# A change to a kernel

A Trainium2 kernel in raw Bass. Each change is traced through the code before it is run; then its result is given, and at the end why.

## The inputs

From the reference program:

~~~python
kernel_name = 'mk_xattn_ffn_d2_seqx_r8_34f4f8'
~~~

The reference program's inputs, by name, type and shape:

~~~text
x: float32 [64, 64, 256]
ctx_2048: float32 [64, 64, 256]
L0_xattn_w_in: float32 [192, 64]
L0_xattn_b_in: float32 [192]
L0_xattn_w_out: float32 [64, 64]
L0_xattn_b_out: float32 [64]
L0_xattn_w_ct: float32 [64, 64]
L0_xattn_b_ct: float32 [64]
L0_ffn_weight: float32 [256, 256]
L0_ffn_scale: float32 [256]
L1_xattn_Wq: float32 [64, 64]
L1_xattn_bq: float32 [64]
L1_xattn_Wk: float32 [64, 64]
L1_xattn_bk: float32 [64]
L1_xattn_Wv: float32 [64, 64]
L1_xattn_bv: float32 [64]
L1_xattn_Wo: float32 [64, 64]
L1_xattn_bo: float32 [64]
L1_ffn_w_up_q: int32 [1024, 256]
L1_ffn_w_up_scale: float32 [1024, 4]
L1_ffn_b_up: float32 [1024]
L1_ffn_w_up_lora_a: float32 [256, 16]
L1_ffn_w_up_lora_b: float32 [16, 1024]
L1_ffn_w_down_q: int32 [256, 1024]
L1_ffn_w_down_scale: float32 [256, 16]
L1_ffn_b_down: float32 [256]
L1_ffn_w_down_lora_a: float32 [1024, 16]
L1_ffn_w_down_lora_b: float32 [16, 256]
~~~

## The kernel

This version passes the check below. Parts that the changes do not touch are left out, as marked.

~~~python
import concourse.bass as bass
from concourse import mybir
from contextlib import ExitStack
BATCH = 64
CH = 64
T = 256
HEADS = 8
HD = CH // HEADS
BAND = 64
FF = 1024
RANK = 16
QBLOCK = 64
P = 128
PAIRS = BATCH // 2
HPP = 2 * HEADS
PARTS = 3
# ... lines 17 to 23 left out
RING = 3
FFN_BLOCKS = 8
# ... lines 26 to 30 left out
FIRST_CHUNK, SECOND_CHUNK = 6, 16
SCORE_BANKS = 3
AHEAD = 3
# ... lines 34 to 39 stand in the diff
    return (i + t // ring, t % ring)
def num(r, ring=RING):
    return r[0] * ring + r[1]
# ... lines 43 to 50 stand in the diff
    jobs = [j for j in JOBS[bank] if layer == 0 or j[0] != "mix"]
    place = [j[0] for j in jobs].index(name)
    r = at(pair, -jobs[place][1])
    if isinstance(r[0], int):
        if not active(pair):
# ... lines 56 to 58 left out
    before = sum(0 <= q + d < PAIRS for q in range(-AHEAD, FIRST_FULL) for _, d in jobs)
    return num(r) * len(jobs) + (before - FIRST_FULL * len(jobs) + place)
def build(nc, a, out):
# ... lines 62 to 70 left out
    stack = ExitStack()
    with stack:
        def sb(name, shape, dt=fp32):
            return stack.enter_context(nc.sbuf_tensor(name, shape, dt))
        def sem(name):
            return stack.enter_context(nc.semaphore(name))
        X = sb("X", [P, PAIRS, T])
        ident = sb("ident", [P, P])
# ... lines 79 to 86 stand in the diff
        ffn_w = sb("ffn_w", [P, FFN_BLOCKS, 512])
        up_w = ffn_w[:, 0:FFN_BLOCKS // 2, :].rearrange("p (b n) c -> p b (n c)", b=2)
        down_w = ffn_w[:, FFN_BLOCKS // 2:FFN_BLOCKS, :].rearrange("p n (k t) -> p (n k) t", t=T)
# ... lines 90 to 98 left out
        Qs = sb("Qs", [P, RING, HPP, T], bf16)
        Ks = sb("Ks", [P, RING, HPP, T], bf16)
        probs = sb("probs", [P, 8, 2 * T])
# ... lines 102 to 112 stand in the diff
        max_rows = sb("max_rows", [PARTS * HPP, 2, P], bf16)
        heads_sb = sb("heads_sb", [P, 2 * T])
# ... lines 115 to 122 stand in the diff
        ff0_xn = [probs[:, 2 + n // 2, n % 2 * T:(n % 2 + 1) * T] for n in range(FF0_RING)]
        junk = probs[:, 4, :].rearrange("p (a t) -> p a t", a=2)
        xT = (Ks[:, 0:2, :, :].rearrange("p a h t -> p (a h t)").bitcast(fp32)[:, 0:4 * T * 2]
# ... lines 126 to 133 left out
        bank = [stack.enter_context(nc.psum_tensor(f"bank{n}", [P, 512], fp32)) for n in range(8)]
        exp_bank, pv_bank = bank[2:4], bank[4]
        score_bank = [bank[0], bank[1], bank[5]]
        job_bank = {"A": bank[6], "B": bank[7]}
# ... lines 138 to 155 left out
        prep_read = sem("prep_read")
# ... lines 157 to 163 left out
        ln_std = sem("ln_std")
        ln_ready = sem("ln_ready")
# ... lines 166 to 173 stand in the diff
        f_xT = sem("f_xT")
        f_xTs = sem("f_xTs")
# ... lines 176 to 198 left out
        PREP_BLOCKS = FFN_BLOCKS
        PREP_BANKS = bank[2:5]
# ... lines 201 to 223 left out
        def early(n, heads=range(HPP)):
# ... lines 225 to 229 left out
        TAIL = ((PAIRS - 1) // RING, (PAIRS - 1) % RING)
        TAIL_NORM = PAIRS - CHUNK
        def wait_job(e, s, l, b, name, pair, what):
            n = job_order(l, b, name, pair)
            if n is not None:
                e.wait_ge(s[f"{b}_{what}"], n + 1)
        def wait_bank(e, s, l, b, name, pair):
            n = job_order(l, b, name, pair)
            if not (isinstance(n, int) and n == 0):
                e.wait_ge(s[f"{b}_read"], n)
        def wait_some(e, s, value):
            if not (isinstance(value, int) and value <= 0):
                e.wait_ge(s, value)
        def wait_apart(e, *waits):
            for w, v in waits:
                if v is not None and not (isinstance(v, int) and v <= 0):
                    e.wait_ge(w, v)
                    if not isinstance(v, int):
                        e.sem_inc(passed, 1)
        def job_wait(s, l, b, name, pair, what):
            n = job_order(l, b, name, pair)
            return s[f"{b}_{what}"], None if n is None else n + 1
        block = stack.enter_context(nc.Block())
        def sync_attention(e, l):
            s = L[l]
            q_stack, k_stack = Qs[:, :, :, :].tensor, Ks[:, :, :, :].tensor
            def load_side(pair):
                if not active(pair):
                    return
                if l == 0:
                    wait_apart(e, (s["gated"], num(pair) - RING + 1))
                else:
                    wait_apart(e, job_wait(s, l, "A", "v", at(pair, -RING), "filled"))
                e.dma_start(side[:, pair[1], :], ctx_dram[num(pair)]).then_inc(s[f"side_in{pair[1]}"], 16)
            n, slot = PARTS * HD, HPP * T
            row = RING * slot
            def lay_out(pair):
                if not active(pair):
# ... lines 268 to 281 stand in the diff
                u = pair[1]
                first = u * slot
                e.wait_ge(s[f"q_in{u}"], (pair[0] + 1) * PARTS * 16)
                for i in range(1, PARTS):
                    e.dma_start(Qs[i * n:(i + 1) * n, u, :, :], Qs[0:n, u, :, :]).then_inc(s[f"stack_in{u}"], 16)
                e.wait_ge(s[f"k_in{u}"], (pair[0] + 1) * PARTS * 16)
# ... lines 288 to 313 left out
        def _(e):
# ... lines 315 to 327 left out
            e.wait_ge(L[0]["B_read"], JOBS_B)
            sync_attention(e, 1)
            with e.Fori(0, PAIRS // CHUNK) as c:
                e.wait_ge(g_upd, c * CHUNK + CHUNK)
                e.dma_start(out_dram[:, bass.ds(c * CHUNK, CHUNK), :],
                            X[:, bass.ds(c * CHUNK, CHUNK), :]).then_inc(stored, 16)
            e.wait_ge(stored, PAIRS // CHUNK * 16)
# ... lines 335 to 341 stand in the diff
                    return
                n = num(pair) * HPP + h
# ... lines 344 to 346 left out
                dst = bank_of(pair, h)
                if l == 0:
                    nc.tensor.matmul(dst[:, 0:2 * win], ident16[:, :], band16[:, :], start=True, stop=False)
                for blk in range(2):
                    last = nc.tensor.matmul(dst[:, blk * win:(blk + 1) * win],
# ... lines 352 to 355 left out
            def shifted_head(pair, h):
# ... lines 357 to 362 left out
                dst = exp_bank[h % 2]
                for blk in range(2):
                    last = nc.tensor.matmul(dst[:, blk * win:(blk + 1) * win],
# ... lines 366 to 369 left out
            def values_group(pair, g):
# ... lines 371 to 374 left out
                else:
                    e.wait_ge(s["exped"], num(pair) * HPP + 4 * g + 4)
                if g == 0:
                    wait_job(e, s, l, "A", "v", pair, "read")
                if g == 0:
                    wait_some(e, s["heads_out"], num(pair))
# ... lines 381 to 393 stand in the diff
                if not active(pair):
                    return
                wait()
# ... lines 397 to 402 stand in the diff
                src = side if l else xn
                wait_bank(e, s, l, "A", "v", pair)
                for blk in range(2):
                    last = nc.tensor.matmul(job_bank["A"][:, blk * P:(blk + 1) * P],
                                            src[:, pair[1], blk * P:(blk + 1) * P], w[:, WV, :],
                                            start=True, stop=True)
                last.then_inc(s["A_filled"], 1)
# ... lines 410 to 416 left out
            def turn_heads(pair):
# ... lines 418 to 421 left out
                for blk in range(2):
                    for seq in range(2):
                        last = nc.tensor.transpose(job_bank["A"][:, (2 * blk + seq) * P:(2 * blk + seq + 1) * P],
# ... lines 425 to 427 left out
            def turn_back(pair):
                if not active(pair):
                    return
                wait_bank(e, s, l, "B", "back", pair)
                wait_job(e, s, l, "A", "heads", pair, "read")
                for blk in range(2):
                    last = nc.tensor.transpose(job_bank["B"][:, blk * P:(blk + 1) * P],
                                               normed[:, pair[1], blk, :, :].rearrange("p a c -> p (a c)"), ident[:, :])
                last.then_inc(s["B_filled"], 1)
            tail = {0: lambda: values_group(TAIL, 3), 2: lambda: turn_heads(TAIL), 4: lambda: turn_back(TAIL),
# ... lines 438 to 456 stand in the diff
                        turn_back(m1)
                    if h == 8:
                        project_v(p2)
                    if h == 10:
                        project("B", "out", m1, WO, mixed_in[:, :],
                                lambda: wait_job(e, s, l, "B", "back", m1, "read"))
# ... lines 463 to 469 stand in the diff
                    if h % 4 == VALUES_AT[l]:
                        values_group(m1 if h < 4 else r, (h // 4 - 1) % 4)
            def run(first):
                iterations(e, iteration, extra and (lambda n: extra(e, n)), last=False, first=first)
            return iteration, run, tail
        def tensor_prepare(e, n):
            if n not in PREP_JOBS:
                return
            for job in PREP_JOBS[n]:
                wait_some(e, prep_read, job - len(PREP_BANKS) + 1)
                dst = PREP_BANKS[job % len(PREP_BANKS)]
                if job < 4:
                    blk, half = job // 2, job % 2
                    last = nc.tensor.matmul(dst[:, :], lora_in[:, blk * P:(blk + 1) * P],
                                            lora_out[:, half * 512:(half + 1) * 512], start=True, stop=True)
                else:
                    for k in range(2):
                        hb = 2 * (job - 4) + k
                        last = nc.tensor.matmul(dst[:, k * T:(k + 1) * T],
                                                lora_in[:, T + hb * P:T + (hb + 1) * P],
                                                lora_out[:, FF:FF + T], start=True, stop=True)
                last.then_inc(prep_ps, 1)
            if n == -2:
# ... lines 493 to 500 stand in the diff
        def _(e):
            e.wait_ge(lora_loaded, 2 * 16)
            tensor_prepare(e, -AHEAD - 1)
            e.wait_ge(weights0_in, 2 * 16)
            _, run, tail = tensor_attention(e, 0, tensor_prepare)
            run(-AHEAD)
            def ff0(pair):
                n, u = num(pair, FF0_RING), pair[1]
                if active(pair, FF0_RING):
                    e.wait_ge(f_xn, n + 1)
                    wait_some(e, f_xTs, n - 1)
                    for blk in range(2):
                        last = nc.tensor.transpose(bank[u % 2][:, blk * P:(blk + 1) * P],
# ... lines 514 to 517 left out
                if active(late, FF0_RING):
                    e.wait_ge(f_xTs, n + 1)
                    wait_some(e, f_keep, n - 1 if ff0_early(late) else n - FF0_RING + 1)
                    for blk in range(2):
                        last = nc.tensor.matmul(ff0_bank(late)[:, 0:T], ff0_xT[u][:, blk * P:(blk + 1) * P],
# ... lines 523 to 560 left out
            def down_chunk(c, cu):
                e.wait_ge(g_relu, HB * c + HB)
                for j in range(CHUNK):
                    wait_some(e, g_upd, CHUNK * c + j - 1)
                    for hb in range(HB):
                        last = nc.tensor.matmul(bank[4 + j % 2][:, 0:T],
# ... lines 567 to 585 left out
        def scalar_attention(e, l, extra=None):
            s = L[l]
            b = att_b[l]
            win, start = win_of[l], start_of[l]
            def exp_head(pair, h):
                if not active(pair):
                    return
                n = num(pair) * HPP + h
                e.wait_ge(s["shifted"], n + 1)
                if h % 4 == 0:
# ... lines 596 to 624 stand in the diff
                wait_job(e, s, l, "A", "v", pair, "filled")
                wait_some(e, s["pv_done"], (num(pair) - RING + 1) * 4)
                wide = V[:, pair[1], :].rearrange("p (n c) -> p n c", c=V_STEP)[:, :, 0:4 * 32]
                nc.scalar.activation(wide.rearrange("p n (j c) -> p n j c", c=32)[:, :, :, 0:HD],
                                     job_bank["A"][:, 0:2 * P].rearrange("p (n j d) -> p n j d", j=4, d=HD),
                                     ACT.Copy).then_inc(s["A_read"], 1)
# ... lines 631 to 648 left out
            def relu(pair):
                if not active(pair):
                    return
                wait_job(e, s, l, "B", "out", pair, "filled")
                wait_some(e, s["gated"], num(pair))
                nc.scalar.activation(relu_out, job_bank["B"][:, 0:T], ACT.Relu,
                                     bias=out_bias[:, 0:1]).then_inc(s["B_read"], 1)
            tail = {1: lambda: heads_out(TAIL), 4: lambda: back_out(TAIL)}
            if l == 0:
                tail[6] = lambda: relu(TAIL)
# ... lines 659 to 682 stand in the diff
                        relu(m1)
                    if h == 12:
                        max_out("A", p1, 0)
# ... lines 686 to 709 left out
        def scalar_prepare(e, n):
            scalar_loads(e, n)
            if n == -AHEAD:
                e.wait_ge(consts_in, CONSTS * 16)
                nc.scalar.activation(ident16[:, :], ident[:, :], ACT.Copy).then_inc(rounded, 1)
                nc.scalar.activation(band16[:, :], band_raw, ACT.Copy).then_inc(rounded, 1)
                e.wait_ge(cleared_q, 3)
            for job in PREP_JOBS.get(n, ()):
                e.wait_ge(prep_ps, job + 1)
                nc.scalar.activation(ffn_w[:, job, :], PREP_BANKS[job % 3][:, :], ACT.Copy).then_inc(prep_read, 1)
            if n == -2:
# ... lines 721 to 727 stand in the diff
            if n == TAIL_NORM + 1:
                e.wait_ge(ln_var, 3)
                scalar_sqrt(0, TAIL_NORM)
        @block.scalar
        def _(e):
            e.dma_start(lora_in, a["lora_in"]).then_inc(lora_loaded, 16)
            e.dma_start(lora_out, a["lora_out"]).then_inc(lora_loaded, 16)
            e.dma_start(att_w[1][:, :, :], a["att_w1"]).then_inc(weights1_in, 16)
            e.dma_start(att_b[1][:, :], a["att_b1"]).then_inc(weights1_in, 16)
# ... lines 737 to 745 left out
            _, run, tail = scalar_attention(e, 0, scalar_prepare)
# ... lines 747 to 878 left out
        def gain_clip(e, chunk, first, end):
            c, done = slice(first, end), 8 * chunk
# ... lines 881 to 884 left out
            nc.vector.tensor_tensor(tmp[:, 1, c], gain[:, c], tmp[:, 0, c], ALU.mult).then_inc(f_step, 1)
            e.wait_ge(f_step, done + 4)
            nc.vector.tensor_scalar(tmp[:, 1, c], tmp[:, 1, c], FFN_EPS, None, ALU.max).then_inc(f_step, 1)
            e.wait_ge(f_step, done + 5)
            nc.vector.reciprocal(tmp[:, 3, c], tmp[:, 1, c]).then_inc(f_step, 1)
            e.wait_ge(f_step, done + 6)
            nc.vector.tensor_scalar(tmp[:, 3, c], tmp[:, 3, c], MAX_NORM, 1.0, ALU.mult, ALU.min).then_inc(f_step, 1)
            e.wait_ge(f_step, done + 7)
# ... lines 893 to 899 stand in the diff
            if n in (0, 1) and h % 3 == 1 and h < 15:
                ff0_update(e, FIRST_CHUNK + 5 * n + h // 3)
# ... lines 902 to 914 left out
        def vector_apply(pair_value, dst, signal):
            nc.vector.tensor_scalar(dst, X[:, pair_value, :], mean[:, bass.ds(pair_value, 1)],
                                    rstd[:, bass.ds(pair_value, 1)], ALU.subtract, ALU.mult).then_inc(signal, 1)
        def vector_attention(e, l, extra=None, within=None):
            s = L[l]
            b = att_b[l]
            win = win_of[l]
            def apply(pair):
                if not active(pair):
                    return
# ... lines 925 to 931 stand in the diff
                    return
                if h % HEADS == 0:
                    wait_job(e, s, l, *(("A", "max0"), ("B", "max1"))[h // HEADS], at(pair, -RING), "filled")
                e.wait_ge(s["scored"], num(pair) * HPP + h + 1)
# ... lines 936 to 948 stand in the diff
                here = bass.ds(trip - 1, 1)
# ... lines 950 to 962 stand in the diff
                    return
                wait_job(e, s, l, "A", "heads", pair, "filled")
                turned = (job_bank["A"][:, :].rearrange("p (n c) -> p n c", c=32)[:, :, 0:2 * (HD + 1)]
# ... lines 966 to 972 stand in the diff
                    ALU.mult).then_inc(s["A_read"], 1)
            def update(pair):
                if not active(pair):
# ... lines 976 to 982 stand in the diff
                wait_job(e, s, l, "B", last, pair, "read")
                vector_stats(e, num(pair))
            tail = {3: lambda: normalise(TAIL), 8: lambda: update(TAIL)}
            def iteration(r):
                p1, p3, m1 = at(r, 1), at(r, AHEAD), at(r, -1)
                for h in range(HPP):
                    if within and isinstance(r[0], int):
                        within(e, num(r), h)
                    if h == 5:
                        normalise(m1)
                    if h == 6:
                        apply(at(r, AHEAD + 1))
# ... lines 995 to 1008 stand in the diff
                        split_max(e, nc.vector, s, l, p1 if h else r, 1 - h // HEADS)
            def run(first, loop_from=1):
                iterations(e, iteration, extra and (lambda n: extra(e, n)), last=False, first=first,
# ... lines 1012 to 1014 left out
        def _(e):
# ... lines 1016 to 1022 left out
            apply, _, run, tail = vector_attention(e, 0, vector_prepare)
# ... lines 1024 to 1063 left out
            tail = next_tail
# ... lines 1065 to 1080 left out
                update_chunk(c)
                norm_chunk(c + 2)
            update_chunk(PAIRS // CHUNK - 2)
# ... lines 1084 to 1118 stand in the diff
                    return
                wait_apart(e, (s["exped"], num(pair) * HPP + 4 * g + 4))
                first = (g % 2) * 4
                half = P // 2
# ... lines 1123 to 1131 left out
            def add_unpacked(trip):
                wait_apart(e, (dequant, trip))
                here = bass.ds(trip - 1, 1)
                nc.gpsimd.tensor_tensor(ffn_w[:, here, :], ffn_w[:, here, :], ffn_scaled[:, here, :],
                                        ALU.add).then_inc(ffn_ready, 1)
            def gate(pair):
                if not active(pair):
                    return
                wait_job(e, s, l, "B", "out", pair, "read")
                e.wait_ge(s[f"side_in{pair[1]}"], (pair[0] + 1) * 16)
                wait_job(e, s, l, "B", "mix", at(pair, -1), "filled")
                nc.gpsimd.tensor_tensor(gated, relu_out, side[:, pair[1], :],
                                        ALU.mult).then_inc(s["gated"], 1)
            def iteration(r):
                p1, p3, m1 = at(r, 1), at(r, AHEAD), at(r, -1)
# ... lines 1147 to 1165 stand in the diff
            if n == PAIRS - 1:
                e.wait_ge(ff0_in, FF0_LOADS * 16)
                for blk in range(2):
                    nc.gpsimd.tensor_tensor(ff0_w[:, blk, :], ff0_w[:, blk, :], ff0_scale[:, :],
                                            ALU.mult).then_inc(ff0_scaled, 1)
# ... lines 1171 to 1187 left out
def _bd(m):
    import numpy as np
    z = np.zeros_like(m)
    return np.block([[m, z], [z, m]])
def _layouts(i):
# ... lines 1193 to 1226 stand in the diff
        "rope": rope,
        "att_w0": c(np.stack(w0, 1)), "att_w1": c(np.stack(w1, 1)),
        "att_b0": c(np.stack(b0, 1)), "att_b1": c(np.stack(b1, 1)),
# ... lines 1230 to 1253 left out
~~~

## The check

Each version is built for the chip and then run in the instruction-level simulator with its race detector on. The run must end, and the outputs must be finite and agree with the reference within bounds. A version can fail by a data race, a semaphore race, a deadlock, NaN or inf, wrong values, a read of memory that it has not written, or a refusal by the build. The simulator fills memory that was never written with NaN and refuses most reads of bytes that still belong to an earlier tile.

## Change 1, to the kernel above

~~~diff
--- before.py
+++ after.py
@@ -34,6 +34,8 @@
 V_STEP = 4 * 32 + HD + 1
 MINUS_ONES = -(1.0 + 383 / 2 ** 16)
 COPY_ROW = 72
+def place_of(head, seq):
+    return 2 * (head % 2) + (seq + head // 2) % 2, head // 4
 def at(r, k, ring=RING):
     i, u = r
     t = u + k
@@ -43,8 +45,8 @@
 def active(r, ring=RING):
     return not isinstance(r[0], int) or 0 <= num(r, ring) < PAIRS
 JOBS = {
-    "A": [("q", AHEAD), ("heads", -1), ("v", 2), ("max0", 1)],
-    "B": [("max1", 0), ("k", AHEAD), ("back", -1), ("out", -1), ("mix", -1)],
+    "A": [("qk", AHEAD), ("heads", -1), ("v", 2), ("max0", 1)],
+    "B": [("qk", AHEAD), ("max1", 0), ("back", -1), ("out", -1), ("mix", -1)],
 }
 FIRST_FULL, LAST_FULL = 1, PAIRS - 1 - AHEAD
 def job_order(layer, bank, name, pair):
@@ -79,8 +81,8 @@
         ident16 = sb("ident16", [P, P], bf16)
         band16 = sb("band16", [P, 2 * WIN], bf16)
         rope = sb("rope", [P, 2, T])
-        att_w = [sb("att_w0", [P, 5, P]), sb("att_w1", [P, 4, P])]
-        att_b = [sb("att_b0", [P, 5]), sb("att_b1", [P, 4])]
+        att_w = [sb("att_w0", [P, 4, P]), sb("att_w1", [P, 4, P])]
+        att_b = [sb("att_b0", [P, 4]), sb("att_b1", [P, 3])]
         out_bias = sb("out_bias", [P, 2])
         ff0_w = sb("ff0_w", [P, 2, T])
         ff0_scale = sb("ff0_scale", [P, T])
@@ -102,11 +104,9 @@
         V = sb("V", [P, RING, 2 * 4 * V_STEP])
         xn = sb("xn", [P, RING, T])
         side = sb("side", [P, RING, T])
-        Qp = sb("Qp", [P, RING, PARTS, T], bf16)
-        Kp = sb("Kp", [P, RING, PARTS, T], bf16)
-        q_rest = sb("q_rest", [P, RING, T])
-        k_rest = sb("k_rest", [P, RING, T])
-        rot = sb("rot", [P, 4, T])
+        QKp = sb("QKp", [P, RING, PARTS, 2 * T], bf16)
+        qk_rest = sb("qk_rest", [P, RING, 2 * T])
+        rot = sb("rot", [P, 2, 2 * T])
         row_max = sb("row_max", [P, RING, HPP, 2])
         max_parts = sb("max_parts", [P, 2, PARTS, HPP], bf16)
         max_rest = sb("max_rest", [P, 2, HPP])
@@ -115,8 +115,8 @@
         rcp = sb("rcp", [P, HPP, 2])
         normed = sb("normed", [P, RING, 2, 2, CH])
         mixed_in = sb("mixed_in", [P, T])
-        relu_out = rot[:, 0, :]
-        gated = rot[:, 1, :]
+        relu_out = rot[:, 0, 0:T]
+        gated = rot[:, 0, T:2 * T]
         band_raw = rot[:, :, :].rearrange("p a t -> p (a t)")[:, 0:2 * WIN]
         ff = sb("ff", [P, PAIRS, T])
         ff0_xT = [probs[:, n // 2, n % 2 * T:(n % 2 + 1) * T] for n in range(FF0_RING)]
@@ -166,8 +166,8 @@
         L = []
         for l in range(2):
             L.append({n: sem(f"L{l}_{n}") for n in (
-                "xn_ready", "side_in0", "side_in1", "side_in2", "A_filled", "A_read", "B_filled", "B_read", "q_high", "k_high",
-                "q_mid", "k_mid", "q_parts", "k_parts", "turned", "rot_mul", "rot_sum", "q_in0", "q_in1", "q_in2", "k_in0", "k_in1", "k_in2",
+                "xn_ready", "side_in0", "side_in1", "side_in2", "A_filled", "A_read", "B_filled", "B_read",
+                "qk_high", "qk_mid", "qk_parts", "turned", "rot_mul", "rot_sum", "q_in0", "q_in1", "q_in2", "k_in0", "k_in1", "k_in2",
                 "stack_in0", "stack_in1", "stack_in2", "scored", "maxed", "max_step0", "max_step1", "max_parts0", "max_parts1", "max_in0", "max_in1", "shifted", "exped",
                 "masked", "mask_step", "pv_done", "heads_out", "rcp_done", "mixed", "relued", "gated")})
         f_xn = sem("f_xn")
@@ -268,14 +268,13 @@
                     return
                 u = pair[1]
                 first = u * slot
-                wait_apart(e, (s["q_parts"], num(pair) + 1), (s["shifted"], (num(pair) - RING + 1) * HPP))
+                wait_apart(e, (s["qk_parts"], num(pair) + 1), (s["shifted"], (num(pair) - RING + 1) * HPP))
                 for j in range(PARTS):
-                    dst = bass.AP(q_stack, first + j * row, [[PARTS * row, HD], [T, HPP], [1, T]])
-                    e.dma_start(dst, Qp[:, u, j, :]).then_inc(s[f"q_in{u}"], 16)
-                e.wait_ge(s["k_parts"], num(pair) + 1)
+                    dst = bass.AP(q_stack, first + j * row, [[PARTS * row, HD], [2 * T, HEADS], [1, 2 * T]])
+                    e.dma_start(dst, QKp[0:P:2, u, j, :]).then_inc(s[f"q_in{u}"], 16)
                 for i in range(PARTS):
                     e.dma_start(Ks[COPY_ROW + i * HD:COPY_ROW + (i + 1) * HD, u, :, :],
-                                Kp[:, u, i, :]).then_inc(s[f"k_in{u}"], 16)
+                                QKp[1:P:2, u, i, :]).then_inc(s[f"k_in{u}"], 16)
             def replicate(pair):
                 if not active(pair):
                     return
@@ -335,7 +334,7 @@
         def tensor_attention(e, l, extra=None):
             s = L[l]
             w = att_w[l]
-            WQ, WK, WV, WO = 0, 1, 2, 3
+            WV, WO, MIX = (1, 2, 3) if l == 0 else (2, 3, None)
             win, start = win_of[l], start_of[l]
             def score_head(pair, h):
                 if not active(pair):
@@ -381,13 +380,14 @@
                 dst = pv_bank
                 for blk in range(2):
                     for j in range(4):
-                        head = 4 * g + j
-                        first = (g // 2) * T + start(blk)
-                        column = (blk * 4 + g) * V_STEP + 32 * j - (g % 2) * (HD + 1)
-                        last = nc.tensor.matmul(dst[32 * j:32 * j + 32, first:first + win],
+                        head, seq = (4 * g + j) // 2, j % 2
+                        col, second = place_of(head, seq)
+                        first = seq * T + start(blk)
+                        column = (blk * 4 + seq * 2 + head // 4) * V_STEP + 32 * (head % 4) - second * (HD + 1)
+                        last = nc.tensor.matmul(dst[32 * col:32 * col + 32, first:first + win],
                                                 V[:, pair[1], column:column + 32],
-                                                probs[:, head % 8, blk * win:(blk + 1) * win],
-                                                start=(g % 2 == 0 and blk == 0), stop=(g % 2 == 1 and blk == 1),
+                                                probs[:, (4 * g + j) % 8, blk * win:(blk + 1) * win],
+                                                start=(g == 0 and blk == 0), stop=(g == 3 and blk == 1),
                                                 skip_group_check=True)
                 last.then_inc(s["pv_done"], 1)
             def project(b, name, pair, weight, source, wait):
@@ -397,6 +397,23 @@
                 wait_bank(e, s, l, b, name, pair)
                 nc.tensor.matmul(job_bank[b][:, 0:T], w[:, weight, :], source,
                                  start=True, stop=True).then_inc(s[f"{b}_filled"], 1)
+            def project_qk(pair):
+                if not active(pair):
+                    return
+                u = pair[1]
+                e.wait_ge(s["xn_ready"], num(pair) + 1)
+                if l:
+                    e.wait_ge(s[f"side_in{u}"], (pair[0] + 1) * 16)
+                wait_bank(e, s, l, "A", "qk", pair)
+                wait_bank(e, s, l, "B", "qk", pair)
+                sources = (xn, side) if l else (xn,)
+                for n, src in enumerate(sources):
+                    last = {}
+                    for bk, rows in (("A", slice(0, CH)), ("B", slice(CH, P))):
+                        last[bk] = nc.tensor.matmul(job_bank[bk][:, 0:T], w[rows, n, :], src[rows, u, :],
+                                                    start=(n == 0), stop=(n == len(sources) - 1))
+                last["A"].then_inc(s["A_filled"], 1)
+                last["B"].then_inc(s["B_filled"], 1)
             def project_v(pair):
                 if not active(pair):
                     return
@@ -438,19 +455,14 @@
                     5: lambda: project("B", "out", TAIL, WO, mixed_in[:, :],
                                        lambda: wait_job(e, s, l, "B", "back", TAIL, "read"))}
             if l == 0:
-                tail[8] = lambda: project("B", "mix", TAIL, 4, gated, lambda: e.wait_ge(s["gated"], PAIRS))
+                tail[8] = lambda: project("B", "mix", TAIL, MIX, gated, lambda: e.wait_ge(s["gated"], PAIRS))
             def iteration(r, heads=range(HPP)):
                 p1, p2, p3, m1 = at(r, 1), at(r, 2), at(r, AHEAD), at(r, -1)
                 for h in heads:
                     if h == 3:
                         turn_max("B", r, 1)
-                    if h == 1:
-                        project("A", "q", p3, WQ, xn[:, p3[1], :],
-                                lambda: e.wait_ge(s["xn_ready"], num(p3) + 1))
-                    if h == 4 + l:
-                        project("B", "k", p3, WK,
-                                (side if l else xn)[:, p3[1], :],
-                                lambda: l and e.wait_ge(s[f"side_in{p3[1]}"], (p3[0] + 1) * 16))
+                    if h == 0:
+                        project_qk(p3)
                     if h == 5:
                         turn_heads(m1)
                     if h == 8:
@@ -463,7 +475,7 @@
                     if h == 12:
                         turn_max("A", p1, 0)
                     if h == 14 and l == 0:
-                        project("B", "mix", m1, 4, gated,
+                        project("B", "mix", m1, MIX, gated,
                                 lambda: e.wait_ge(s["gated"], num(m1) + 1))
                     score_head(p1, h)
                     shifted_head(r, h)
@@ -493,8 +505,8 @@
                 e.wait_ge(weights1_in, 2 * 16)
                 wait_some(e, prep_read, PREP_BLOCKS - 2)
                 for l in range(2):
-                    last = nc.tensor.matmul(PREP_BANKS[PREP_BLOCKS % 3][:, l:l + 1], att_w[l][:, 3, :],
-                                            att_b[l][:, 2:3], start=True, stop=True)
+                    last = nc.tensor.matmul(PREP_BANKS[PREP_BLOCKS % 3][:, l:l + 1], att_w[l][:, 2 + l, :],
+                                            att_b[l][:, 1:2], start=True, stop=True)
                 last.then_inc(prep_ps, 1)
                 e.wait_ge(prep_read, PREP_BLOCKS + 2)
         @block.tensor
@@ -596,29 +608,30 @@
                     wait_some(e, s["pv_done"], num(pair) * 4 + h // 4 - 1)
                 nc.scalar.activation(probs[:, h % 8, 0:2 * win], exp_bank[h % 2][:, 0:2 * win], ACT.Exp,
                                      scale=SCALE).then_inc(s["exped"], 1)
-            def high_part(bk, name, pair, parts, column):
+            def high_part(pair):
                 if not active(pair):
                     return
                 u = pair[1]
-                wait_some(e, s[f"{name}_in{u}"], pair[0] * PARTS * 16)
+                wait_some(e, s[f"q_in{u}"], pair[0] * PARTS * 16)
+                wait_some(e, s[f"k_in{u}"], pair[0] * PARTS * 16)
                 if l == 0:
-                    wait_job(e, s, l, bk, name, pair, "filled")
-                    nc.scalar.activation(parts[:, u, 0, :], job_bank[bk][:, 0:T], ACT.Identity,
-                                         bias=b[:, column:column + 1]).then_inc(s[f"{name}_high"], 1)
+                    for seq, bk in enumerate("AB"):
+                        wait_job(e, s, l, bk, "qk", pair, "filled")
+                        nc.scalar.activation(QKp[:, u, 0, seq * T:(seq + 1) * T], job_bank[bk][:, 0:T], ACT.Identity,
+                                             bias=b[:, 0:1]).then_inc(s["qk_high"], 1)
                 else:
-                    e.wait_ge(s["rot_sum"], num(pair) * 2 + (1 if name == "q" else 2))
-                    rest = q_rest if name == "q" else k_rest
-                    nc.scalar.activation(parts[:, u, 0, :], rest[:, u, :],
-                                         ACT.Copy).then_inc(s[f"{name}_high"], 1)
-            def turn_rows(bk, name, pair, n, column):
-                if not active(pair):
-                    return
-                wait_job(e, s, l, bk, name, pair, "filled")
-                wait_some(e, s["rot_sum"], num(pair) * 2 - 1 + n)
+                    e.wait_ge(s["rot_sum"], num(pair) + 1)
+                    nc.scalar.activation(QKp[:, u, 0, :], qk_rest[:, u, :], ACT.Copy).then_inc(s["qk_high"], 1)
+            def turn_rows(pair):
+                if not active(pair):
+                    return
+                wait_some(e, s["rot_sum"], num(pair))
                 half = P // 2
-                for here, there in ((slice(0, half), slice(half, P)), (slice(half, P), slice(0, half))):
-                    nc.scalar.activation(rot[here, 2 * n + 1, :], job_bank[bk][there, 0:T], ACT.Identity,
-                                         bias=b[there, column:column + 1]).then_inc(s["turned"], 1)
+                for seq, bk in enumerate("AB"):
+                    wait_job(e, s, l, bk, "qk", pair, "filled")
+                    for here, there in ((slice(0, half), slice(half, P)), (slice(half, P), slice(0, half))):
+                        nc.scalar.activation(rot[here, 1, seq * T:(seq + 1) * T], job_bank[bk][there, 0:T], ACT.Identity,
+                                             bias=b[there, 0:1]).then_inc(s["turned"], 1)
             def values_out(pair):
                 if not active(pair):
                     return
@@ -659,24 +672,18 @@
             def iteration(r, heads=range(HPP)):
                 p1, p2, p3, m1 = at(r, 1), at(r, 2), at(r, AHEAD), at(r, -1)
                 for h in heads:
-                    if h == 2 and l == 0:
-                        high_part("A", "q", p3, Qp, 0)
-                    if h == 2 and l == 1:
-                        turn_rows("A", "q", p3, 0, 0)
+                    if h == 1 and l == 0:
+                        high_part(p3)
+                    if h == 1 and l == 1:
+                        turn_rows(p3)
                     if h == 3:
                         max_out("B", r, 1)
                     if h == VALUES_AT[l] + 1:
                         heads_out(m1)
-                    if h == 4 and l == 0:
-                        high_part("B", "k", p3, Kp, 1)
-                    if h == 5 and l == 1:
-                        turn_rows("B", "k", p3, 1, 1)
-                    if h == 6 and l == 1:
-                        high_part("A", "q", p3, Qp, 0)
+                    if h == 7 and l == 1:
+                        high_part(p3)
                     if h == 8:
                         back_out(m1)
-                    if h == 9 and l == 1:
-                        high_part("B", "k", p3, Kp, 1)
                     if h == 8:
                         values_out(p2)
                     if h == 10 and l == 0:
@@ -721,7 +728,7 @@
                 e.wait_ge(prep_ps, PREP_BLOCKS + 1)
                 for l in range(2):
                     nc.scalar.activation(out_bias[:, l:l + 1], PREP_BANKS[PREP_BLOCKS % 3][:, l:l + 1], ACT.Identity,
-                                         bias=att_b[l][:, 3:4]).then_inc(prep_read, 1)
+                                         bias=att_b[l][:, 2:3]).then_inc(prep_read, 1)
             if n == -2:
                 e.wait_ge(ln_var, 2)
                 scalar_sqrt(EARLY, PAIRS)
@@ -893,7 +900,7 @@
             nc.vector.tensor_tensor(gain[:, c], gain[:, c], tmp[:, 3, c], ALU.mult).then_inc(f_step, 1)
             e.wait_ge(f_step, done + 8)
         def vector_within(e, n, h):
-            if n == -1 and h == 2:
+            if n == -1 and h == 0:
                 gain_norm(e, 1, FIRST_CHUNK, PAIRS)
             if n == -1 and h == 6:
                 gain_clip(e, 1, FIRST_CHUNK, PAIRS)
@@ -925,7 +932,7 @@
                 if l == 0:
                     wait_job(e, s, l, "A", "v", at(pair, -RING), "filled")
                 else:
-                    wait_job(e, s, l, "A", "q", at(pair, -RING), "filled")
+                    wait_job(e, s, l, "A", "qk", at(pair, -RING), "filled")
                 vector_apply(num(pair), xn[:, pair[1], :], s["xn_ready"])
             def maximum(pair, h):
                 if not active(pair):
@@ -936,13 +943,14 @@
                 nc.vector.tensor_reduce(row_max[:, pair[1], h, :],
                                         bank_of(pair, h)[:, 0:2 * win].rearrange("p (b k) -> p b k", b=2),
                                         AX.X, ALU.max).then_inc(s["maxed"], 1)
-            def rest_of(bk, name, pair, parts, rest, column):
-                if not active(pair):
-                    return
-                e.wait_ge(s[f"{name}_high"], num(pair) + 1)
-                wait_some(e, s[f"{name}_parts"], num(pair) - RING + 1)
-                nc.vector.scalar_tensor_tensor(out=rest[:, pair[1], :], in0=job_bank[bk][:, 0:T],
-                                               scalar=b[:, column:column + 1], in1=parts[:, pair[1], 0, :],
+            def rest_of(pair, seq):
+                if not active(pair):
+                    return
+                bk, here = "AB"[seq], slice(seq * T, (seq + 1) * T)
+                e.wait_ge(s["qk_high"], num(pair) * 2 + seq + 1)
+                wait_some(e, s["qk_parts"], num(pair) - RING + 1)
+                nc.vector.scalar_tensor_tensor(out=qk_rest[:, pair[1], here], in0=job_bank[bk][:, 0:T],
+                                               scalar=b[:, 0:1], in1=QKp[:, pair[1], 0, here],
                                                op0=ALU.add, op1=ALU.subtract).then_inc(s[f"{bk}_read"], 1)
             def unpack(trip):
                 e.wait_ge(ffn_in, trip * 32)
@@ -950,13 +958,14 @@
                 nc.vector.scalar_tensor_tensor(out=ffn_scaled[:, here, :], in0=ffn_raw[:, here, :], scalar=7.5,
                                                in1=ffn_scaled[:, here, :], op0=ALU.subtract,
                                                op1=ALU.mult).then_inc(dequant, 1)
-            def rotate(bk, name, pair, n, column):
-                if not active(pair):
-                    return
-                e.wait_ge(s["turned"], num(pair) * 4 + 2 * n + 2)
-                wait_some(e, s["rot_sum"], num(pair) * 2 - 1 + n)
-                nc.vector.scalar_tensor_tensor(out=rot[:, 2 * n, :], in0=job_bank[bk][:, 0:T],
-                                               scalar=b[:, column:column + 1], in1=rope[:, 0, :],
+            def rotate(pair, seq):
+                if not active(pair):
+                    return
+                bk = "AB"[seq]
+                e.wait_ge(s["turned"], num(pair) * 4 + 2 * seq + 2)
+                wait_some(e, s["rot_sum"], num(pair))
+                nc.vector.scalar_tensor_tensor(out=rot[:, 0, seq * T:(seq + 1) * T], in0=job_bank[bk][:, 0:T],
+                                               scalar=b[:, 0:1], in1=rope[:, 0, :],
                                                op0=ALU.add, op1=ALU.mult).then_inc(s[f"{bk}_read"], 1)
             def normalise(pair):
                 if not active(pair):
@@ -966,7 +975,7 @@
                           .rearrange("p n (i d) -> p n i d", i=2))
                 nc.vector.reciprocal(rcp[:, :, :], turned[:, :, :, HD]).then_inc(s["rcp_done"], 1)
                 e.wait_ge(s["rcp_done"], num(pair) + 1)
-                wait_job(e, s, l, "B", "back", at(pair, -RING), "filled")
+                wait_job(e, s, l, "B", "back", at(pair, 1 - RING), "filled")
                 nc.vector.tensor_tensor(
                     normed[:, pair[1], :, :, :].rearrange("p a b (j i d) -> p (a b j) i d", i=2, d=HD),
                     turned[:, :, :, 0:HD], rcp[:, :, :].unsqueeze(3).broadcast_to([P, HPP, 2, HD]),
@@ -976,7 +985,7 @@
                     return
                 last = "mix" if l == 0 else "out"
                 wait_job(e, s, l, "B", last, pair, "filled")
-                bias = b[:, 4:5] if l == 0 else out_bias[:, 1:2]
+                bias = b[:, 3:4] if l == 0 else out_bias[:, 1:2]
                 nc.vector.scalar_tensor_tensor(out=X[:, num(pair), :], in0=job_bank["B"][:, 0:T], scalar=bias,
                                                in1=X[:, num(pair), :], op0=ALU.add,
                                                op1=ALU.add).then_inc(s["B_read"], 1)
@@ -995,14 +1004,8 @@
                     if h == (14, 10)[l]:
                         update(m1)
                     maximum(p1, h)
-                    if h == 2 and l == 1:
-                        rotate("A", "q", p3, 0, 0)
-                    if h == 5 and l == 1:
-                        rotate("B", "k", p3, 1, 1)
-                    if h == 2 and l == 0:
-                        rest_of("A", "q", p3, Qp, q_rest, 0)
-                    if h == 4 and l == 0:
-                        rest_of("B", "k", p3, Kp, k_rest, 1)
+                    if h in (1, 2):
+                        (rotate if l else rest_of)(p3, h - 1)
                     if l == 0 and h == 12 and r[1] == 1 and not isinstance(r[0], int):
                         unpack(r[0])
                     if l == 0 and h in (0, HEADS):
@@ -1084,35 +1087,35 @@
             update_chunk(PAIRS // CHUNK - 1)
         def pool_attention(e, l, extra=None):
             s = L[l]
-            def split(name, pair, parts, rest, mid, done):
-                if not active(pair):
-                    return
-                u = pair[1]
-                bk = "A" if name == "q" else "B"
+            def split(pair):
+                if not active(pair):
+                    return
+                u, n = pair[1], num(pair)
+                parts, rest, mid = QKp[:, u, :, :], qk_rest[:, u, :], s["qk_mid"]
                 if l == 0:
-                    wait_apart(e, job_wait(s, l, bk, name, pair, "read"))
-                    n, total = num(pair), 1
+                    wait_apart(e, job_wait(s, l, "A", "qk", pair, "read"), job_wait(s, l, "B", "qk", pair, "read"))
+                    total = 1
                 else:
-                    e.wait_ge(s[f"{name}_high"], num(pair) + 1)
-                    nc.gpsimd.tensor_tensor(rest[:, u, :], rest[:, u, :], parts[:, u, 0, :],
-                                            ALU.subtract).then_inc(s[mid], 1)
-                    wait_apart(e, (s[mid], num(pair) * 2 + 1))
-                    n, total = num(pair), 2
-                nc.gpsimd.tensor_scalar(parts[:, u, 1, :], rest[:, u, :], 1.0, None,
-                                        ALU.mult).then_inc(s[mid], 1)
-                e.wait_ge(s[mid], (n + 1) * total)
-                nc.gpsimd.tensor_tensor(parts[:, u, 2, :], rest[:, u, :], parts[:, u, 1, :],
-                                        ALU.subtract).then_inc(s[done], 1)
-            def rot_sum(bk, name, pair, n, rest):
-                if not active(pair):
-                    return
-                e.wait_ge(s["turned"], num(pair) * 4 + 2 * n + 2)
-                nc.gpsimd.tensor_tensor(rot[:, 2 * n + 1, :], rot[:, 2 * n + 1, :], rope[:, 1, :],
+                    e.wait_ge(s["qk_high"], n + 1)
+                    nc.gpsimd.tensor_tensor(rest, rest, parts[:, 0, :], ALU.subtract).then_inc(mid, 1)
+                    wait_apart(e, (mid, n * 2 + 1))
+                    total = 2
+                nc.gpsimd.tensor_scalar(parts[:, 1, :], rest, 1.0, None, ALU.mult).then_inc(mid, 1)
+                e.wait_ge(mid, (n + 1) * total)
+                nc.gpsimd.tensor_tensor(parts[:, 2, :], rest, parts[:, 1, :],
+                                        ALU.subtract).then_inc(s["qk_parts"], 1)
+            def rot_sum(pair):
+                if not active(pair):
+                    return
+                e.wait_ge(s["turned"], num(pair) * 4 + 4)
+                turned = rot[:, 1, :].rearrange("p (s t) -> p s t", s=2)
+                nc.gpsimd.tensor_tensor(turned, turned, rope[:, 1, :].unsqueeze(1).broadcast_to([P, 2, T]),
                                         ALU.mult).then_inc(s["rot_mul"], 1)
-                wait_job(e, s, l, bk, name, pair, "read")
-                e.wait_ge(s["rot_mul"], num(pair) * 2 + n + 1)
-                wait_some(e, s[f"{name}_parts"], num(pair) - RING + 1)
-                nc.gpsimd.tensor_tensor(rest[:, pair[1], :], rot[:, 2 * n, :], rot[:, 2 * n + 1, :],
+                wait_job(e, s, l, "A", "qk", pair, "read")
+                wait_job(e, s, l, "B", "qk", pair, "read")
+                e.wait_ge(s["rot_mul"], num(pair) + 1)
+                wait_some(e, s["qk_parts"], num(pair) - RING + 1)
+                nc.gpsimd.tensor_tensor(qk_rest[:, pair[1], :], rot[:, 0, :], rot[:, 1, :],
                                         ALU.add).then_inc(s["rot_sum"], 1)
             def mask_group(pair, g):
                 if not active(pair):
@@ -1147,19 +1150,16 @@
                 if l == 0:
                     mask_group(m1, 3)
                     mask_group(r, 0)
-                    split("q", p3, Qp, q_rest, "q_mid", "q_parts")
+                    split(p3)
                     mask_group(r, 1)
-                    split("k", p3, Kp, k_rest, "k_mid", "k_parts")
                     gate(m1)
                     mask_group(r, 2)
                     if r[1] == 2 and not isinstance(r[0], int):
                         add_unpacked(r[0])
                 else:
-                    rot_sum("A", "q", p3, 0, q_rest)
-                    rot_sum("B", "k", p3, 1, k_rest)
-                    split("q", p3, Qp, q_rest, "q_mid", "q_parts")
+                    rot_sum(p3)
+                    split(p3)
                     split_max(e, nc.gpsimd, s, l, p1, 0)
-                    split("k", p3, Kp, k_rest, "k_mid", "k_parts")
                     split_max(e, nc.gpsimd, s, l, p1, 1)
             iterations(e, iteration, extra and (lambda n: extra(e, n)), last=(l == 0))
         def pool_prepare(e, n):
@@ -1193,34 +1193,39 @@
     import numpy as np
     f = {k: np.asarray(v) for k, v in i.items()}
     dh = np.arange(CH).reshape(HEADS, HD).T.reshape(-1)
-    packed = np.arange(CH).reshape(2, 4, HD).swapaxes(0, 1).reshape(-1)
+    packed = np.empty((2, 4, 2, HD), int)
+    for seq in range(2):
+        for head in range(HEADS):
+            packed[(seq, *place_of(head, seq))] = seq * CH + head * HD + np.arange(HD)
+    packed = packed.reshape(-1)
     w_in, b_in = f["L0_xattn_w_in"], f["L0_xattn_b_in"]
     wq, wk, wv = w_in[0:CH], w_in[CH:2 * CH], w_in[2 * CH:3 * CH]
     bq, bk, bv = b_in[0:CH], b_in[CH:2 * CH], b_in[2 * CH:3 * CH]
-    w0 = [wq[dh].T, wk[dh].T, wv.T, f["L0_xattn_w_out"].T[packed], f["L0_xattn_w_ct"]]
-    b0 = [bq[dh], bk[dh], bv[packed], f["L0_xattn_b_out"], f["L0_xattn_b_ct"]]
+    def beside(q_part, k_part):
+        return np.stack([q_part, k_part], -1).reshape(*q_part.shape[:-1], P)
+    w0 = [beside(wq[dh].T, wk[dh].T), wv.T, f["L0_xattn_w_out"].T, f["L0_xattn_w_ct"]]
+    b0 = [beside(bq[dh], bk[dh]), bv, f["L0_xattn_b_out"], f["L0_xattn_b_ct"]]
     wq, wk, bq, bk = f["L1_xattn_Wq"], f["L1_xattn_Wk"], f["L1_xattn_bq"], f["L1_xattn_bk"]
-    w1 = [wq[dh].T, wk[dh].T, f["L1_xattn_Wv"].T, f["L1_xattn_Wo"].T[packed]]
-    b1 = [bq[dh], bk[dh], f["L1_xattn_bv"][packed], f["L1_xattn_bo"]]
+    none = np.zeros_like(wq)
+    w1 = [beside(wq[dh].T, none), beside(none, wk[dh].T), f["L1_xattn_Wv"].T, f["L1_xattn_Wo"].T]
+    b1 = [beside(bq[dh], bk[dh]), f["L1_xattn_bv"], f["L1_xattn_bo"]]
     inv = (1.0 / 10000.0 ** (np.arange(0, HD, 2, dtype=np.float32) / HD)).astype(np.float32)
     ang = np.arange(T, dtype=np.float32)[None, :] * np.concatenate([inv, inv])[:, None]
     sign = np.where(np.arange(HD) < HD // 2, -1.0, 1.0)[:, None]
     cs = np.stack([np.cos(ang), np.sin(ang) * sign], 1).astype(np.float32)
-    rope = np.tile(np.repeat(cs, HEADS, axis=0), (2, 1, 1))
+    rope = np.repeat(cs, 2 * HEADS, axis=0)
     q = np.arange(P)[:, None]
     k = np.arange(WIN)[None, :]
     band = np.concatenate([np.where(abs((q + b * P) - (k + b * BAND)) <= BAND, 0.0, OUTSIDE) for b in range(2)], 1)
     c = np.ascontiguousarray
-    def spread(per_sequence):
-        m = per_sequence.reshape(2, HD, HEADS, *per_sequence.shape[1:])
-        return m.swapaxes(0, 1).reshape(P, *per_sequence.shape[1:])
     def blocks(m):
         return m.reshape(-1, P, m.shape[1]).swapaxes(0, 1).reshape(P, FFN_BLOCKS // 2, 512)
-    w0 = [spread(_bd(w).T).T if n < 2 else _bd(w) for n, w in enumerate(w0)]
-    w1 = [spread(_bd(w).T).T if n < 2 else _bd(w) for n, w in enumerate(w1)]
-    b0 = [spread(np.tile(b, 2)) if n < 2 else np.tile(b, 2) for n, b in enumerate(b0)]
-    b1 = [spread(np.tile(b, 2)) if n < 2 else np.tile(b, 2) for n, b in enumerate(b1)]
-    rope = spread(rope)
+    w0 = [np.tile(w, (2, 1)) if w.shape[1] == P else _bd(w) for w in w0]
+    w1 = [np.tile(w, (2, 1)) if w.shape[1] == P else _bd(w) for w in w1]
+    b0 = [v if len(v) == P else np.tile(v, 2) for v in b0]
+    b1 = [v if len(v) == P else np.tile(v, 2) for v in b1]
+    for w, b, n in ((w0, b0, 2), (w1, b1, 3)):
+        w[n], b[1] = w[n][packed], b[1][packed]
     return {
         "x": f["x"], "ctx": f["ctx_2048"],
         "ident": np.eye(P, dtype=np.float32), "band": band.astype(np.float32),
~~~

### Trace

1. Hunks in order.
- `place_of(head, seq)`: a new output placement (column block, first or second).
- `JOBS`: `q` and `k` merge into `qk`, first in both banks.
- `att_w0` 5→4 slots; `att_b` 5→4 and 4→3.
- `QKp`, `qk_rest`, `rot [P,2,2T]` replace the split buffers; `relu_out` and `gated` become halves of `rot[:,0]`.
- Semaphores: `qk_high`, `qk_mid`, `qk_parts`.
- `lay_out`: strided sources.
- Tensor: weight indices, `values_group` placement, `project_qk` at h=0.
- Prep bias indices.
- Scalar: `high_part`, `turn_rows` at h=1 and 7.
- Vector: `gain_norm` at h=0, `rest_of`/`rotate` at h=1,2, `normalise` wait, bias index.
- Pool: merged `split`, `rot_sum`.
- `_layouts`: interleaved weights, permuted output rows.

2. Is each bank's job order the issue order? Tensor per iteration issues `project_qk(p3)` at h=0, `turn_max("B")` h=3, `turn_heads` h=5, `turn_back` and `project_v` h=8, `out` h=10, `turn_max("A")` h=12, `mix` h=14. A gives qk, heads, v, max0; B gives qk, max1, back, out, mix. Both match the lists. Layer 0 still has 4 and 5 jobs per pair. The reads agree: `rest_of(p3,0)` increments A_read once, `rest_of(p3,1)` B_read once; `rotate` does likewise in layer 1.

3. The symbolic count. For layer 0 bank B, `before` over q=-3..0 is 4 (qk) + 1 (max1) = 5. For back of pair 0, at iteration 1: 1*5 + 5 - 5 + 2 = 7. By hand: five jobs through iteration 0 (indices 0..4), then qk 5, max1 6, back 7. The formula is exact. `normalise` now waits for back of pair n-2; at iteration 3 it normalises pair 2 and waits for pair 0, filled during iteration 1. That is stronger than the ring of three demands, and already issued.

4. `project_qk` operands: `w[rows, n, :]` and `src[rows, u, :]` are 64 rows from partition 0 or 64, output 128×256 fp32, 1 KiB of one bank. Could two row tiles write one bank together? A is written only by rows 0:64, B only by 64:128, so each row tile has its own bank. In layer 1 the issue is A0, B0, A1, B1, with `start` only on n=0 in each bank; neither start clears the other bank's bits. The tensor-engine page of the Trainium skill says matmuls complete in program order.

5. `apply` in layer 1 waits for A's qk `filled` before overwriting `xn[u]`. Does that cover B's read of xn? A_filled is on A1, and B0, the only B matmul reading xn, was issued before A1. It is covered by that completion order. `side` in layer 1 is released by `v` filled, later again.

6. Layer change: `wait_bank` skips n=0, so what keeps layer 1's first write to B (now at h=0) behind layer 0's last read? `project_qk` waits `side_in{u}`, and sync has `e.wait_ge(L[0]["B_read"], JOBS_B)` before `sync_attention(e, 1)`. Every layer-0 B read, `update(TAIL)` included, precedes the load, hence both matmuls. The same chain ends the mix read of `gated` and the gate read of `relu_out` before `rotate` writes `rot[:,0]`, because `rotate` follows `turned`, which follows A_filled. The position of load_side inside the sync iteration, and ff0's bank choice, are left out.

7. Values. idx = 4g+j gives head idx//2, seq idx%2.
- g=0: (h0,s0)→col 0, (h0,s1)→1, (h1,s0)→2, (h1,s1)→3.
- g=1: (h2,s0)→1, (h2,s1)→0, (h3,s0)→3, (h3,s1)→2.
- g=2 repeats g=0 with second=1; g=3 repeats g=1.

Four distinct column blocks per group, and each (col, seq) holds heads h and h+4. Only g=0, blk 0 has `start`. Is the s1 half of quadrant 0, first written at g=1, safe without it? The PSUM page says a first matmul clears bits over the whole bank in its quadrant, so g=1 finds clear bits and overwrites; blk 1 and g=2 then add correctly. All 32 partitions of each quadrant are written. Stale sums are ruled out.

8. V columns: `values_out` puts seq*64+head*8+d of a block at n=seq*2+head//4, j=head%4. `column` uses exactly those. With second=1 the start is 9 lower; for head 4, seq 0, blk 0 it is 137-9=128, the nine-column gap of n=0, as the old odd groups used. It is never negative, since second implies n≥1. The maximum width is unchanged.

9. After the transposes, `normed` columns are seq*64+col*16+second*8+d. `packed` has shape (2,4,2,8) in that order, holding seq*64+head*8+d, and permutes rows of `_bd(Wo.T)` and of the tiled bv together. w0 uses index 2, w1 index 3; WO is 2 and 3; prep uses `2 + l` with `att_b[:,1:2]`; output bias is `[:,2:3]` in both; ct bias `b[:,3:4]`. Numbers agree.

10. QK rows: `beside` gives row d*16+head*2+(0 for q, 1 for k). `rope` repeated 16 times per d matches, and swapping partition halves pairs d with d±4. `QKp[0:P:2]` therefore iterates (d, head): 64×512 elements into [8][8][512] at partition 3d+j, column head*512+seq*256. `QKp[1:P:2]` into 8×4096 contiguous columns gives the same head index 2*head+seq. Q, K, maxima and probs all use that one index. Three DMAs per side still make 48 per pair. The DMA's partition step sits in dim 0, as the DMA page asks.

11. Part hazards, layer 0: pair n, `high_part` waits `q_in` and `k_in` for the slot's old three-DMA batches, writes A's half (qk_high 2n+1), then B's (2n+2). `rest_of` waits 2n+seq+1, so scalar may read B while vector reads A: different banks. `split` waits both reads; qk_mid is n+1. `lay_out` waits qk_parts n+1 before both sides. Layer 1: turned 4n+2 and 4n+4, rot_sum n+1, qk_high n+1, qk_mid 2n+1 then 2n+2. `rotate` and `turn_rows` wait rot_sum ≥ n before reusing rot. All totals fit one increment per pair.

12. Is there a cycle? Vector stops at h=1 for scalar's h=1, which needs tensor's h=0 project and shifted head 0; tensor's h=0 needs vector's `update` of the preceding iteration, whose mix was issued at h=14. Tensor h=3 needs vector h=2, which needs scores through h=2 and scalar's h=1. Layer 1 pool: `split` waits scalar h=7, needing exps of the first half-heads, whose maxima were finished an iteration earlier. No cycle shows. `gain_norm` moves ahead of the earlier `rotate`, as before it preceded h=2's; its body is left out.

13. Space: QKp 9216 bytes equals the old pair, qk_rest 6144 equals, rot 4096 equals; weights shrink. `band_raw` lies in the same flat bytes of `rot`. The broadcast rope operand is an ordinary free-dimension step of zero on SBUF.

14. Forecast: a pass. The riskiest new access is layer 1's first unguarded write of bank B at h=0, closed by the `L[0]["B_read"]` wait in front of the side loads; next is the single `start` per quadrant, closed by `start=(g == 0 and blk == 0)` clearing the whole bank. The remaining risk is a prologue stall in unseen sync or ff0 lines.

Verdict before the run: it passes the check (chance of passing: 79 in 100).

### Result

The version passed the check. It also gave the right result on a Trainium2 chip.

## Why change 1 passed

A near version produced NaN or inf:

~~~text
NonfiniteError: rcp has 8192 nonfinite elements, 25%
~~~

From that version to this one:

~~~diff
--- before.py
+++ after.py
@@ -388,5 +388,5 @@
                                                 V[:, pair[1], column:column + 32],
                                                 probs[:, (4 * g + j) % 8, blk * win:(blk + 1) * win],
-                                                start=(second == 0 and blk == 0), stop=(second == 1 and blk == 1),
+                                                start=(g == 0 and blk == 0), stop=(g == 3 and blk == 1),
                                                 skip_group_check=True)
                 last.then_inc(s["pv_done"], 1)
@@ -901,5 +901,5 @@
             e.wait_ge(f_step, done + 8)
         def vector_within(e, n, h):
-            if n == -1 and h == 2:
+            if n == -1 and h == 0:
                 gain_norm(e, 1, FIRST_CHUNK, PAIRS)
             if n == -1 and h == 6:
~~~

The easiest place to break is the shared PSUM bank in `values_group`. In quadrant 0, group 0 writes head 0 of sequence 0, group 1 writes head 2 of sequence 1 in the other column half, and groups 2 and 3 must add heads 4 and 6 to them.

The deciding rule is on the PSUM page: a first matmul clears the written-bits of its whole bank in its quadrant, and a later matmul without that flag overwrites where the bit is clear. `start=(g == 0 and blk == 0)` therefore starts each quadrant once. Group 1 overwrites on clear bits, and groups 2 and 3 add.

The near version had `start=(second == 0 and blk == 0)`. Since `second` is `head // 4`, group 1 starts too. It clears the bits of group 0's columns in the same quadrant, so group 2 overwrites them. The window of group 2 begins `second * (HD + 1)` = 9 columns early, so the first nine rows receive the gap columns, likely zeros; the lines that clear them are left out. The denominator in those rows becomes 0 and its reciprocal infinite.

The share fits: one of two sequences, for one of two head slots, in every quadrant, is 25%. `rcp` itself holds 4096 elements, but `normalise` reads it as `rcp[:, :, :].unsqueeze(3).broadcast_to([P, HPP, 2, HD])`, which has 32768 elements, and the message's 8192 is 25% of those. The `gain_norm` line also differs, but nothing ties it to `rcp`.

The trace in hindsight. The forecast was right. Step 7 decided it: it asked whether the sequence-1 half is safe without its own start and closed that with the whole-bank clearing rule, which the near version's failure confirms.

One false phrase stands in step 11: "All totals fit one increment per pair." By the code, `qk_high` in layer 0 and `qk_mid` in layer 1 rise by 2 per pair, and `turned` by 4; the waits listed in that step are right.

Step 6 rested on the left-out place of the side loads and ff0's bank choice, step 12 on `gain_norm`'s left-out body. The result settles the prologue stall that step 14 left open: the run ended.

To carry over. When a change alters which matmul groups share a PSUM bank and quadrant, list the groups per quadrant in issue order and check that the first of them has the start, and that no other start comes there while a partial sum must still be added to.
